# A change to a kernel

A Trainium2 kernel in raw Bass. Each change is traced through the code before it is run; then its result is given, and at the end why.

## The inputs

From the reference program:

~~~python
kernel_name = 'mk_adj_resnorm_d1_adj_64_a9d521'
_drawn_inputs = setup_inputs
def setup_inputs(seed: int = 0):
    np.random.seed(seed)
    _w = jnp.asarray
    def _rec_inputs():
        import jax
        import jax.numpy as jnp
        _gk = jax.random.key(seed)
        x = -9.806e-05 + 1 * jax.random.normal(jax.random.fold_in(_gk, 1), (8192, 64), jnp.float32)
        _a = jax.random.bernoulli(jax.random.fold_in(_gk, 2), 0.000976562, (8192, 8192))
        adj = _a.astype(jnp.int32)
        return x, adj
    x, adj = _rec_inputs()
    def _L0_gnn_setup():
        import jax, jax.numpy as jnp
        import numpy as np
        ALPHA = 0.2
        NEG_BIG = -9000000000000000.0
        key = jax.random.key(seed)
        k1, k2, k3, k4, k5 = jax.random.split(key, 5)
        N, M, F_in, F_out = (8192, 8192, 64, 64)
        item_embs = jax.random.normal(k1, (N, F_in), dtype=jnp.float32)
        entity_embs = jax.random.normal(k2, (M, F_in), dtype=jnp.float32)
        adj = jax.random.randint(k3, (N, M), 0, 2, dtype=jnp.int32)
        W = jax.random.normal(k4, (F_in, F_out), dtype=jnp.float32)
        a = jax.random.normal(k5, (2 * F_out, 1), dtype=jnp.float32)
        return {'item_embs': item_embs, 'entity_embs': entity_embs, 'adj': adj, 'W': W, 'a': a}
    _L0_gnn_all = _L0_gnn_setup()
    _L0_gnn_in = {k: v for k, v in _L0_gnn_all.items() if k in ('entity_embs', 'W', 'a', )}
    del _L0_gnn_all
    return {
        "x": x,
        "adj": adj,
        "L0_gnn_entity_embs": _L0_gnn_in["entity_embs"],
        "L0_gnn_W": _L0_gnn_in["W"],
        "L0_gnn_a": _L0_gnn_in["a"],
    }
def setup_inputs(seed=0):
    import zlib
    import numpy as np
    out = dict(_drawn_inputs(seed))
    spreads = {}
    factors = {}
    for name, (base, spread) in spreads.items():
        noise = np.random.default_rng([zlib.crc32(name.encode()), seed]).standard_normal(out[name].shape)
        drawn = base * np.exp(spread * noise) if base else spread * noise
        out[name] = jnp.asarray(drawn.astype(out[name].dtype))
    for name, factor in factors.items():
        out[name] = (out[name] * factor).astype(out[name].dtype)
    return out
~~~

## The kernel

This version passes the check below.

~~~python
import concourse.bass as bass
from concourse import mybir
from contextlib import ExitStack
def gat_resnorm_kernel(
    nc: bass.Bass,
    x: bass.AP,
    adj: bass.AP,
    ent: bass.AP,
    w: bass.AP,
    a: bass.AP,
    out: bass.AP,
):
    fp32 = mybir.dt.float32
    bf16 = mybir.dt.bfloat16
    ALU = mybir.AluOpType
    ACT = mybir.ActivationFunctionType
    AX = mybir.AxisListType
    P = 128
    N, F = x.shape
    M = ent.shape[0]
    SB = 512
    NB = SB // P
    NS = N // SB
    NT = M // P
    NPAIR = NT // 2
    NC = 4
    QC = M // NC
    CT = QC // P
    LH = 2
    LB = NB // LH
    SLOTS = 6
    TURN = 3
    assert TURN * NC % SLOTS == 0 and NS % TURN == 1
    NQ = NC * NB
    G = 32
    LEAD = 4
    ALPHA = 0.2
    BIG = 2.0 ** 53
    EPS = 1e-5
    CREDIT = 4
    NX = 8
    XP, XO = 8, 6
    NXT = NT // XP
    ND = NT - NXT
    RELU_AHEAD, ADD_AHEAD = 4, 1
    FREE = NX + 1
    assert ND % NX == 0 and ND % LEAD == 0
    GP = 3
    NGP = NPAIR // CREDIT * GP
    x_rows = x.rearrange("(n p) f -> p n f", p=P)
    out_rows = out.rearrange("(n p) f -> p n f", p=P)
    adj_rows = adj.rearrange("(n p) m -> p n m", p=P)
    ent_tiles = ent.rearrange("(t p) f -> p t f", p=P)
    ctx = ExitStack()
    with ctx:
        def sb(name, shape, dt):
            return ctx.enter_context(nc.sbuf_tensor(name, shape, dt))
        def pb(name, shape, dt):
            return ctx.enter_context(nc.psum_tensor(name, shape, dt))
        def sem(name):
            return ctx.enter_context(nc.semaphore(name))
        marks = [sb(f"marks{i}", [P, NB, QC], bf16) for i in range(SLOTS)]
        v_bcast = sb("v_bcast", [P, M], fp32)
        ent_sb = sb("ent_sb", [P, NT, F], fp32)
        expo = sb("expo", [P, NX, SB], fp32)
        relu_x = sb("relu_x", [P, SB], fp32)
        probs = sb("probs", [P, CREDIT, 2, SB], fp32)
        dsum = sb("dsum", [P, 2, SB], fp32)
        w8_bcast = sb("w8_bcast", [P, TURN, SB], fp32)
        hsum = sb("hsum", [P, SB], fp32)
        w8_diag = hsum
        x_sb = sb("x_sb", [P, NB, F], fp32)
        y_a = sb("y_a", [P, NB, F], fp32)
        y_b = sb("y_b", [P, NB, F], fp32)
        d_rows = sb("d_rows", [P, TURN, SB], bf16)
        ident_f = sb("ident_f", [P, P], fp32)
        ident_b = sb("ident_b", [P, P], bf16)
        neg_ident = sb("neg_ident", [P, P], bf16)
        ones_b = sb("ones_b", [P, P], bf16)
        den_sb = sb("den_sb", [2 * G, SB], fp32)
        per_g = sb("per_g", [2 * G, 1], fp32)
        ones_f = sb("ones_f", [P, P], fp32)
        fold = sb("fold", [P, F], fp32)
        v_col = sb("v_col", [P, NT], fp32)
        nv8_col = sb("nv8_col", [P, NT], fp32)
        v8_col = sb("v8_col", [P, NT], fp32)
        v2_col = sb("v2_col", [P, NT], fp32)
        w_col = sb("w_col", [P, N // P], fp32)
        mean_ent = sb("mean_ent", [P, 1, F], fp32)
        w_cur = sb("w_cur", [P, NB], fp32)
        w8_cur = sb("w8_cur", [P, NB], fp32)
        vmax_part = sb("vmax_part", [P, TURN, NB, NC], fp32)
        junk = sb("junk", [P, QC], bf16)
        g_a = sb("g_a", [P, NB], fp32)
        g_b = sb("g_b", [P, NB], fp32)
        g_c = sb("g_c", [P, NB], fp32)
        d_parts = sb("d_parts", [P, NB, 3], bf16)
        e_a = sb("e_a", [P, NB, 1], fp32)
        e_b = sb("e_b", [P, NB, 1], fp32)
        e_flag = sb("e_flag", [P, NB, 1], fp32)
        e_rstd = sb("e_rstd", [P, NB, 1], fp32)
        zero = sb("zero", [P, 1, 1], fp32)
        minus_half = sb("minus_half", [P, NB, 1], fp32)
        x_all = probs[:, :, :, :].rearrange("p a b n -> p (a b n)").rearrange("p (n f) -> p n f", f=F)
        prod = marks[4][:, :, :].rearrange("p b m -> p (b m)").bitcast(fp32).rearrange("p (n f) -> p n f", f=F)
        early = marks[5][:, :, :].rearrange("p b m -> p (b m)").bitcast(fp32)
        w_in = early[0:F, 0:F]
        wT = early[0:F, 64:64 + F]
        a_in = early[0:F, 128:130]
        a_wide = early[0:F, 256:256 + 2 * P].rearrange("p (c n) -> p c n", c=2)
        wa = early[:, 512:512 + 2 * F].rearrange("p (c o f) -> p c o f", c=2, o=1)
        v_rows = early[0:NT, 768:768 + P]
        mean_w = early[:, 1024:1024 + P]
        exp_ps = [pb(f"exp_ps{i}", [P, SB], fp32) for i in range(LEAD)]
        exp_x_ps = pb("exp_x_ps", [P, SB], fp32)
        h_ps = pb("h_ps", [P, SB], fp32)
        epi_ps = pb("epi_ps", [P, NB, P], fp32)
        den_ps = pb("den_ps", [P, SB], fp32)
        misc_ps = epi_ps[:, :, :].rearrange("p b f -> p (b f)")
        adj_loaded = [[sem(f"adj_loaded{i}{h}") for h in range(LH)] for i in range(SLOTS)]
        const_loaded = sem("const_loaded")
        x_all_loaded = sem("x_all_loaded")
        ent_loaded = sem("ent_loaded")
        v_bcast_ps_ready = sem("v_bcast_ps_ready")
        v_bcast_ready = sem("v_bcast_ready")
        x_prod = sem("x_prod")
        pool_const = sem("pool_const")
        pro_dve = sem("pro_dve")
        pro_pe = sem("pro_pe")
        marked = sem("marked")
        maxed = sem("maxed")
        guard_step = sem("guard_step")
        d_rows_ps_ready = sem("d_rows_ps_ready")
        d_rows_ready = sem("d_rows_ready")
        w8_diag_ready = sem("w8_diag_ready")
        w8_ps_ready = sem("w8_ps_ready")
        w8_ready = sem("w8_ready")
        masked = sem("masked")
        expo_ready = sem("expo_ready")
        relu_ready = sem("relu_ready")
        x_exp_ready = sem("x_exp_ready")
        exp_done = sem("exp_done")
        summed = sem("summed")
        pv_done = sem("pv_done")
        h_copied = sem("h_copied")
        epi_ready = sem("epi_ready")
        epi_step = sem("epi_step")
        elu_exp = sem("elu_exp")
        rstd_ready = sem("rstd_ready")
        x_loaded = sem("x_loaded")
        out_stored = sem("out_stored")
        PRO_WA, PRO_V, PRO_ROWS, PRO_DVE = 5, 7, 8, 12
        NGUARD = 11
        NEPI = 16
        def slot(ph, c):
            return (ph * NC + c) % SLOTS
        def loads_of_slot(k, ph, c):
            return k * (TURN * NC // SLOTS) + (ph * NC + c) // SLOTS + 1
        STEP = NT // NQ
        MARK_AHEAD, MAX_AHEAD = 3, 1
        MARK_T, MAX_T = 1, 0
        GUARD_AT = (NQ - MAX_AHEAD - 1) * STEP + MAX_T + 1
        def step(s, k, ph, n):
            if isinstance(s, int) and (s + 1) * NQ + n >= NS * NQ:
                return None
            k, ph = after(k, ph)
            if n >= NQ:
                k, ph = after(k, ph)
            return k, ph, n % NQ
        def without_dve(t):
            return t % XP == XO
        def dve_tile(t):
            return t - (t + XP - 1 - XO) // XP
        def back(t, n):
            d = 0
            while n:
                d += 1
                n -= not without_dve(t - d)
            return d
        def pair_of_gpsimd(pair):
            return pair // CREDIT * GP + min(pair % CREDIT, GP)
        def after(k, ph):
            return (k + (ph + 1) // TURN, (ph + 1) % TURN)
        def superblocks(eng, period):
            period(0, 0, 0, first=True)
            with eng.Fori(0, (NS - 1 - TURN) // TURN) as k:
                for ph in range(1, TURN + 1):
                    period(k * TURN + ph, *after(k, ph - 1))
            for s in range(NS - TURN, NS):
                period(s, s // TURN, s % TURN, last=(s == NS - 1))
        block = ctx.enter_context(nc.Block())
        @block.sync
        def _(sp):
            sp.dma_start(w_in, w).then_inc(const_loaded, 16)
            for c in range(2):
                sp.dma_start(a_in[:, c:c + 1], a[c * F:(c + 1) * F, :]).then_inc(const_loaded, 16)
            sp.dma_start(ent_sb[:, :, :], ent_tiles).then_inc(ent_loaded, 16)
            sp.dma_start(x_all, x_rows).then_inc(x_all_loaded, 16)
            sp.dma_start(x_sb[:, :, :], x_rows[:, 0:NB, :]).then_inc(x_loaded, 16)
            def store(s):
                sp.wait_ge(epi_step, (s + 1) * NEPI)
                sp.dma_start(out_rows[:, bass.ds(s * NB, NB), :], y_b[:, :, :]).then_inc(out_stored, 16)
            with sp.Fori(0, NS - 1) as s:
                store(s)
                sp.dma_start(x_sb[:, :, :], x_rows[:, bass.ds((s + 1) * NB, NB), :]).then_inc(x_loaded, 16)
            store(NS - 1)
            sp.wait_ge(out_stored, 16 * NS)
        @block.gpsimd
        def _(pool):
            def load(s, ph, c):
                for h in range(LH):
                    pool.dma_start(marks[slot(ph, c)][:, h * LB:(h + 1) * LB, :],
                                   adj_rows[:, bass.ds(s * NB + h * LB, LB), c * QC:(c + 1) * QC])\
                        .then_inc(adj_loaded[slot(ph, c)][h], 16)
            pool.memset(ident_f[:, :], 0.0).then_inc(pool_const, 1)
            pool.wait_ge(pool_const, 1)
            pool.affine_select(out=ident_f[:, :], in_=ident_f[:, :], compare_op=ALU.not_equal, fill=1.0,
                               base=0, pattern=[[-1, P]], channel_multiplier=1).then_inc(pool_const, 1)
            pool.memset(ones_f[:, :], 1.0).then_inc(pool_const, 1)
            pool.memset(mean_w, 1.0 / M).then_inc(pool_const, 1)
            pool.memset(ones_b[:, :], 1.0).then_inc(pool_const, 1)
            pool.memset(minus_half[:, :, :], -0.5).then_inc(pool_const, 1)
            pool.memset(per_g[:, :], 1.0 / G).then_inc(pool_const, 1)
            pool.memset(zero[:, :, :], 0.0).then_inc(pool_const, 1)
            pool.memset(d_rows[:, :, :], 0.0).then_inc(pool_const, 1)
            pool.wait_ge(ent_loaded, 16)
            for c in range(NC):
                load(0, 0, c)
            pool.wait_ge(pro_dve, PRO_WA)
            pool.wait_ge(x_all_loaded, 16)
            pool.tensor_tensor(x_all, x_all, wa[:, 0, :, :].broadcast_to([P, N // P, F]), ALU.mult)\
                .then_inc(x_prod, 1)
            pool.wait_ge(pro_dve, PRO_V)
            load(1, 1, 0)
            pool.wait_ge(pro_dve, PRO_DVE)
            pool.wait_ge(pro_pe, 4)
            load(1, 1, 1)
            def period(s, k, ph, first=False, last=False):
                _, ph1 = after(k, ph)
                _, ph2 = after(k, ph1)
                for pair in range(NPAIR):
                    if pair % CREDIT < GP:
                        n = s * NGP + pair_of_gpsimd(pair)
                        pool.wait_ge(exp_done, (s * NPAIR + pair + 1) * 2 + FREE)
                        if pair == 0:
                            if not first:
                                pool.wait_ge(epi_ready, s)
                            pool.tensor_tensor(dsum[:, :, :], probs[:, 0, :, :],
                                               zero[:, :, :].broadcast_to([P, 2, SB]), ALU.add)\
                                .then_inc(summed, 1)
                        else:
                            pool.wait_ge(summed, n + GP)
                            pool.tensor_tensor(dsum[:, :, :], dsum[:, :, :], probs[:, pair % CREDIT, :, :],
                                               ALU.add).then_inc(summed, 1)
                    if pair == 6 and not last:
                        pool.wait_ge(masked, s * NT + CT)
                        load(s + 1, ph1, 2)
                    if pair == 14 and not last:
                        pool.wait_ge(masked, s * NT + 2 * CT)
                        load(s + 1, ph1, 3)
                    if pair == 22 and not last and not (isinstance(s, int) and s == NS - 2):
                        pool.wait_ge(masked, s * NT + 3 * CT)
                        load(s + 2, ph2, 0)
                    if pair == 30 and not last and not (isinstance(s, int) and s == NS - 2):
                        pool.wait_ge(masked, s * NT + 4 * CT)
                        load(s + 2, ph2, 1)
                    if pair == 12 and not first:
                        pool.wait_ge(epi_step, (s - 1) * NEPI + NEPI - 1)
                        pool.tensor_tensor(e_rstd[:, :, :], e_a[:, :, :], minus_half[:, :, :],
                                           ALU.pow).then_inc(rstd_ready, 1)
            pool.sem_inc(summed, GP)
            superblocks(pool, period)
            pool.wait_ge(epi_step, (NS - 1) * NEPI + NEPI - 1)
            pool.tensor_tensor(e_rstd[:, :, :], e_a[:, :, :], minus_half[:, :, :],
                               ALU.pow).then_inc(rstd_ready, 1)
        @block.scalar
        def _(act):
            def mark(k, ph, q):
                c, b = divmod(q, NB)
                if b % LB == 0:
                    act.wait_ge(adj_loaded[slot(ph, c)][b // LB], loads_of_slot(k, ph, c) * 16)
                piece = marks[slot(ph, c)][:, b, :]
                nc.scalar.activation(piece, piece, ACT.Relu, scale=-BIG, bias=BIG).then_inc(marked, 1)
            def copy_d_rows(s, ph):
                act.wait_ge(d_rows_ps_ready, s + 1)
                nc.scalar.activation(d_rows[0:3, ph, :], misc_ps[0:3, :], ACT.Copy).then_inc(d_rows_ready, 1)
            def diag_w8(s):
                act.wait_ge(guard_step, s * NGUARD + 6)
                for b in range(NB):
                    ins = nc.scalar.activation(w8_diag[:, b * P:(b + 1) * P], ident_f[:, :], ACT.Copy,
                                               scale=w8_cur[:, b:b + 1])
                ins.then_inc(w8_diag_ready, 1)
            def copy_w8(s, ph):
                act.wait_ge(w8_ps_ready, s + 1)
                nc.scalar.activation(w8_bcast[:, ph, :], misc_ps[:, :], ACT.Copy).then_inc(w8_ready, 1)
            def copy_h(s):
                act.wait_ge(pv_done, (s + 1) * NPAIR + CREDIT)
                nc.scalar.activation(den_sb[:, :], den_ps[0:2 * G, :], ACT.Copy)
                nc.scalar.activation(hsum[:, :], h_ps[:, :], ACT.Copy).then_inc(h_copied, 1)
            def exp_of_h(s):
                act.wait_ge(epi_step, s * NEPI + 8)
                nc.scalar.activation(y_b[:, :, :], y_b[:, :, :], ACT.Exp).then_inc(elu_exp, 1)
            def period(s, k, ph, first=False, last=False):
                k1, ph1 = after(k, ph)
                for t in range(NT):
                    g = s * NT + t
                    if without_dve(t):
                        act.wait_ge(x_exp_ready, s * NXT + t // XP + 1)
                        exponents, bias = exp_x_ps[:, :], v2_col
                    else:
                        act.wait_ge(expo_ready, s * ND + dve_tile(t) + 1)
                        exponents, bias = expo[:, dve_tile(t) % NX, :], v_col
                    if t % 2 == 0:
                        act.wait_ge(pv_done, s * NPAIR + t // 2 + 1)
                        if t // 2 % CREDIT < GP:
                            act.wait_ge(summed, s * NGP + pair_of_gpsimd(t // 2) + 1)
                    nc.scalar.activation(probs[:, t // 2 % CREDIT, t % 2, :], exponents, ACT.Exp,
                                         bias=bias[:, t:t + 1]).then_inc(exp_done, 1)
                    if t == 2 and not first:
                        copy_h(s - 1)
                    if t == 18 and not first:
                        exp_of_h(s - 1)
                    if without_dve(t + RELU_AHEAD) and t + RELU_AHEAD < NT:
                        nc.scalar.activation(relu_x[:, :], w8_bcast[:, ph, :], ACT.Relu,
                                             bias=v8_col[:, t + RELU_AHEAD:t + RELU_AHEAD + 1])\
                            .then_inc(relu_ready, 1)
                    if t % STEP == MARK_T and step(s, k, ph, MARK_AHEAD + t // STEP):
                        mark(*step(s, k, ph, MARK_AHEAD + t // STEP))
                    if not last:
                        if t == GUARD_AT + 1:
                            copy_d_rows(s + 1, ph1)
                            diag_w8(s + 1)
                        if t == GUARD_AT + 3:
                            copy_w8(s + 1, ph1)
            act.sem_inc(exp_done, FREE)
            for c in range(NC):
                for q in range(c * NB, (c + 1) * NB):
                    mark(0, 0, q)
                for m in range(c * NB, (c + 1) * NB):
                    act.wait_ge(v_bcast_ps_ready, m + 1)
                    nc.scalar.activation(v_bcast[:, m * SB:(m + 1) * SB], exp_ps[m % LEAD][:, :], ACT.Copy)\
                        .then_inc(v_bcast_ready, 1)
            act.wait_ge(pool_const, 9)
            copy_d_rows(0, 0)
            diag_w8(0)
            copy_w8(0, 0)
            for q in range(MARK_AHEAD):
                mark(0, 1, q)
            superblocks(act, period)
            copy_h(NS - 1)
            exp_of_h(NS - 1)
        @block.vector
        def _(dve):
            def chained(ins, semaphore, count):
                ins.then_inc(semaphore, 1)
                dve.wait_ge(semaphore, count)
            dve.wait_ge(pool_const, 9)
            nc.vector.tensor_copy(ident_b[:, :], ident_f[:, :]).then_inc(pro_dve, 1)
            nc.vector.tensor_scalar(neg_ident[:, :], ident_f[:, :], -1.0, None, ALU.mult).then_inc(pro_dve, 1)
            dve.wait_ge(const_loaded, 48)
            for c in range(2):
                ins = nc.vector.tensor_scalar(a_wide[:, c, :], ones_f[0:F, :], a_in[:, c:c + 1], None, ALU.mult)
            ins.then_inc(pro_dve, 1)
            dve.wait_ge(pro_pe, 1)
            nc.vector.tensor_copy(wT, misc_ps[0:F, 0:F]).then_inc(pro_dve, 1)
            dve.wait_ge(pro_pe, 2)
            chained(nc.vector.tensor_copy(wa[:, :, 0, :],
                                          misc_ps[:, 128:128 + 2 * F].rearrange("p (c f) -> p c f", c=2)),
                    pro_dve, 5)
            dve.wait_ge(ent_loaded, 16)
            chained(nc.vector.tensor_tensor(prod, ent_sb[:, :, :], wa[:, 1, :, :].broadcast_to([P, NT, F]), ALU.mult),
                    pro_dve, 6)
            chained(nc.vector.tensor_reduce(v_col[:, :], prod, AX.X, ALU.add), pro_dve, 7)
            dve.wait_ge(pro_pe, 3)
            nc.vector.tensor_copy(v_rows, epi_ps[0:NT, 0, :]).then_inc(pro_dve, 1)
            nc.vector.tensor_scalar(v8_col[:, :], v_col[:, :], 1.0 - ALPHA, None, ALU.mult)
            nc.vector.tensor_scalar(v2_col[:, :], v_col[:, :], ALPHA, None, ALU.mult)
            nc.vector.tensor_scalar(nv8_col[:, :], v_col[:, :], -(1.0 - ALPHA), None, ALU.mult).then_inc(pro_dve, 1)
            nc.vector.tensor_tensor(fold[:, :], ident_f[:, 0:F], ident_f[:, F:2 * F], ALU.add).then_inc(pro_dve, 1)
            def w_and_mean():
                dve.wait_ge(x_prod, 1)
                nc.vector.tensor_reduce(w_col[:, :], x_all, AX.X, ALU.add).then_inc(pro_dve, 1)
                dve.wait_ge(pro_pe, 4)
                chained(nc.vector.tensor_copy(mean_ent[:, 0, :], epi_ps[:, 1, 0:F]), pro_dve, PRO_DVE)
            def row_max(ph, q):
                c, b = divmod(q, NB)
                nc.vector.tensor_tensor_reduce(out=junk[:, :], in0=v_bcast[:, c * QC:(c + 1) * QC],
                                               in1=marks[slot(ph, c)][:, b, :], scale=1.0,
                                               scalar=-3.0e38, op0=ALU.subtract, op1=ALU.max,
                                               accum_out=vmax_part[:, ph, b, c:c + 1]).then_inc(maxed, 1)
            def guard(s, ph):
                n = s * NGUARD
                dve.wait_ge(maxed, (s + 1) * NQ)
                nc.vector.tensor_reduce(g_a[:, :], vmax_part[:, ph, :, :], AX.X, ALU.max).then_inc(guard_step, 1)
                chained(nc.vector.tensor_copy(w_cur[:, :], w_col[:, bass.ds(s * NB, NB)]), guard_step, n + 2)
                chained(nc.vector.tensor_tensor(g_b[:, :], g_a[:, :], w_cur[:, :], ALU.add), guard_step, n + 3)
                chained(nc.vector.scalar_tensor_tensor(out=g_a[:, :], in0=g_b[:, :], scalar=ALPHA, in1=g_b[:, :],
                                                       op0=ALU.mult, op1=ALU.max), guard_step, n + 4)
                chained(nc.vector.scalar_tensor_tensor(out=g_b[:, :], in0=w_cur[:, :], scalar=ALPHA, in1=g_a[:, :],
                                                       op0=ALU.mult, op1=ALU.subtract), guard_step, n + 5)
                chained(nc.vector.tensor_scalar(w8_cur[:, :], w_cur[:, :], 1.0 - ALPHA, None, ALU.mult),
                        guard_step, n + 6)
                chained(nc.vector.tensor_copy(d_parts[:, :, 0], g_b[:, :]), guard_step, n + 7)
                chained(nc.vector.tensor_tensor(g_a[:, :], g_b[:, :], d_parts[:, :, 0], ALU.subtract),
                        guard_step, n + 8)
                chained(nc.vector.tensor_copy(d_parts[:, :, 1], g_a[:, :]), guard_step, n + 9)
                chained(nc.vector.tensor_tensor(g_c[:, :], g_a[:, :], d_parts[:, :, 1], ALU.subtract),
                        guard_step, n + 10)
                chained(nc.vector.tensor_copy(d_parts[:, :, 2], g_c[:, :]), guard_step, n + 11)
            def wide(col):
                return col.broadcast_to([P, NB, F])
            def end_a(s):
                n = s * NEPI
                h, den = epi_ps[:, :, 0:F], epi_ps[:, :, F:F + 1]
                dve.wait_ge(epi_ready, s + 1)
                chained(nc.vector.tensor_scalar(e_flag[:, :, :], den, 0.0, None, ALU.is_equal), epi_step, n + 1)
                chained(nc.vector.tensor_tensor(e_a[:, :, :], den, e_flag[:, :, :], ALU.add), epi_step, n + 2)
                chained(nc.vector.reciprocal(e_b[:, :, :], e_a[:, :, :]), epi_step, n + 3)
                nc.vector.tensor_tensor(y_a[:, :, :], h, wide(e_b[:, :, :]), ALU.mult).then_inc(epi_step, 1)
                if not (isinstance(s, int) and s == 0):
                    dve.wait_ge(out_stored, s * 16)
                chained(nc.vector.tensor_tensor(y_b[:, :, :], mean_ent[:, :, :].broadcast_to([P, NB, F]),
                                                wide(e_flag[:, :, :]), ALU.mult), epi_step, n + 5)
                chained(nc.vector.tensor_tensor(y_a[:, :, :], y_a[:, :, :], y_b[:, :, :], ALU.add), epi_step, n + 6)
                dve.wait_ge(x_loaded, (s + 1) * 16)
                chained(nc.vector.tensor_tensor(y_a[:, :, :], y_a[:, :, :], x_sb[:, :, :], ALU.add), epi_step, n + 7)
                chained(nc.vector.tensor_scalar(y_b[:, :, :], y_a[:, :, :], 0.0, None, ALU.min), epi_step, n + 8)
            def end_b(s):
                n = s * NEPI
                dve.wait_ge(elu_exp, s + 1)
                chained(nc.vector.scalar_tensor_tensor(out=y_a[:, :, :], in0=y_a[:, :, :], scalar=0.0,
                                                       in1=y_b[:, :, :], op0=ALU.max, op1=ALU.add), epi_step, n + 9)
                chained(nc.vector.scalar_tensor_tensor(out=y_a[:, :, :], in0=y_a[:, :, :], scalar=-1.0,
                                                       in1=x_sb[:, :, :], op0=ALU.add, op1=ALU.add), epi_step, n + 10)
                chained(nc.vector.tensor_reduce(e_a[:, :, 0], y_a[:, :, :], AX.X, ALU.add), epi_step, n + 11)
                chained(nc.vector.scalar_tensor_tensor(out=y_a[:, :, :], in0=wide(e_a[:, :, :]), scalar=-1.0 / F,
                                                       in1=y_a[:, :, :], op0=ALU.mult, op1=ALU.add), epi_step, n + 12)
                chained(nc.vector.tensor_tensor(y_b[:, :, :], y_a[:, :, :], y_a[:, :, :], ALU.mult), epi_step, n + 13)
                chained(nc.vector.tensor_reduce(e_b[:, :, 0], y_b[:, :, :], AX.X, ALU.add), epi_step, n + 14)
                chained(nc.vector.tensor_scalar(e_a[:, :, :], e_b[:, :, :], 1.0 / F, EPS, ALU.mult, ALU.add),
                        epi_step, n + 15)
            def end_c(s):
                n = s * NEPI
                dve.wait_ge(rstd_ready, s + 1)
                nc.vector.tensor_tensor(y_b[:, :, :], y_a[:, :, :], wide(e_rstd[:, :, :]), ALU.mult)\
                    .then_inc(epi_step, 1)
            def period(s, k, ph, first=False, last=False):
                k1, ph1 = after(k, ph)
                for t in range(NT):
                    g = s * NT + t
                    if t == 0:
                        dve.wait_ge(w8_ready, s + 1)
                    n = MAX_AHEAD + t // STEP
                    maximum = step(s, k, ph, n) if t % STEP == MAX_T else None
                    if maximum:
                        dve.wait_ge(marked, (s + 1) * NQ + n + 1)
                        dve.wait_ge(maxed, (s + 1) * NQ + n)
                    if not without_dve(t):
                        dve.wait_ge(masked, g + 1)
                        dve.wait_ge(exp_done, g - back(t, NX) + 1 + FREE)
                        nc.vector.scalar_tensor_tensor(out=expo[:, dve_tile(t) % NX, :], in0=w8_bcast[:, ph, :],
                                                       scalar=nv8_col[:, t:t + 1],
                                                       in1=exp_ps[dve_tile(t) % LEAD][:, :],
                                                       op0=ALU.max, op1=ALU.add).then_inc(expo_ready, 1)
                    if maximum:
                        row_max(*maximum[1:])
                    if not first:
                        if t == 12:
                            end_a(s - 1)
                        if t == 20:
                            end_b(s - 1)
                        if t == 28:
                            end_c(s - 1)
                    if not last and t == GUARD_AT:
                        guard(s + 1, ph1)
            for n in range(NQ + MAX_AHEAD):
                if n % NB == 0 and n < NQ:
                    dve.wait_ge(v_bcast_ready, n + NB)
                dve.wait_ge(marked, n + 1)
                if n:
                    dve.wait_ge(maxed, n)
                row_max(n // NQ, n % NQ)
                if n == NQ - NB:
                    w_and_mean()
                if n == NQ - 1:
                    guard(0, 0)
            superblocks(dve, period)
            end_a(NS - 1)
            end_b(NS - 1)
            end_c(NS - 1)
        @block.tensor
        def _(pe):
            pe.wait_ge(pool_const, 9)
            pe.wait_ge(const_loaded, 48)
            nc.tensor.matmul(misc_ps[0:F, 0:F], w_in, ident_f[0:F, 0:F], start=True, stop=True).then_inc(pro_pe, 1)
            pe.wait_ge(pro_dve, 4)
            for c in range(2):
                mm = nc.tensor.matmul(misc_ps[:, 128 + c * F:128 + (c + 1) * F], a_wide[:, c, :], wT,
                                      start=True, stop=True)
            mm.then_inc(pro_pe, 1)
            pe.wait_ge(pro_dve, 7)
            nc.tensor.matmul(epi_ps[0:NT, 0, :], v_col[:, :], ident_f[:, :], start=True, stop=True)\
                .then_inc(pro_pe, 1)
            pe.wait_ge(pro_dve, PRO_ROWS)
            for t in range(NT):
                m = t // NB
                if t % NB == 0 and m >= LEAD:
                    pe.wait_ge(v_bcast_ready, m - LEAD + 1)
                mm = nc.tensor.matmul(exp_ps[m % LEAD][:, t % NB * P:(t % NB + 1) * P],
                                      ident_f[0:NT, t:t + 1].broadcast_to([NT, P]), v_rows,
                                      start=True, stop=True)
                if t % NB == NB - 1:
                    mm.then_inc(v_bcast_ps_ready, 1)
            for t in range(NT):
                mm = nc.tensor.matmul(epi_ps[:, 1, 0:F], mean_w, ent_sb[:, t, :], start=(t == 0), stop=(t == NT - 1))
            mm.then_inc(pro_pe, 1)
            def mask(s, ph, t, wait=True):
                if without_dve(t):
                    if wait and not (isinstance(s, int) and s == 0 and t < XP):
                        pe.wait_ge(exp_done, s * NT + t - XP + 1 + FREE)
                elif wait:
                    pe.wait_ge(expo_ready, s * ND + dve_tile(t) - LEAD + 1)
                if t == 0:
                    pe.wait_ge(d_rows_ready, s + 1)
                bank = exp_x_ps if without_dve(t) else exp_ps[dve_tile(t) % LEAD]
                nc.tensor.matmul(bank[:, :], ones_b[:, :], d_rows[:, ph, :], start=True, stop=True,
                                 skip_group_check=True)
                for b in range(NB):
                    mm = nc.tensor.matmul(bank[:, b * P:(b + 1) * P], marks[slot(ph, t // CT)][:, b, t % CT * P:(t % CT + 1) * P],
                                          neg_ident[:, :], start=False, stop=True,
                                          skip_group_check=True)
                mm.then_inc(masked, 1)
            def add_relu(s, t):
                pe.wait_ge(relu_ready, s * NXT + t // XP + 1)
                nc.tensor.matmul(exp_x_ps[:, :], ident_f[:, :], relu_x[:, :], start=False, stop=True,
                                 skip_group_check=True).then_inc(x_exp_ready, 1)
            def weighted(s, pair):
                pe.wait_ge(exp_done, (s * NPAIR + pair + 1) * 2 + FREE)
                for i in range(2):
                    mm = nc.tensor.matmul(h_ps[i * F:(i + 1) * F, :], ent_sb[:, 2 * pair + i, :],
                                          probs[:, pair % CREDIT, i, :], start=(pair == 0), stop=(pair == NPAIR - 1),
                                          skip_group_check=True)
                if pair % CREDIT >= GP:
                    for i in range(2):
                        mm = nc.tensor.matmul(den_ps[i * G:(i + 1) * G, :], ones_f[:, 0:G],
                                              probs[:, pair % CREDIT, i, :], start=(pair == GP),
                                              stop=(pair == NPAIR - 1), skip_group_check=True)
                mm.then_inc(pv_done, 1)
            def guard_rows(s):
                pe.wait_ge(guard_step, s * NGUARD + 11)
                if not (isinstance(s, int) and s == 0):
                    pe.wait_ge(w8_ready, s)
                for b in range(NB):
                    mm = nc.tensor.matmul(misc_ps[0:3, b * P:(b + 1) * P], d_parts[:, b, :], ident_b[:, :],
                                          start=True, stop=True)
                mm.then_inc(d_rows_ps_ready, 1)
            def guard_w8(s):
                pe.wait_ge(d_rows_ready, s + 1)
                pe.wait_ge(w8_diag_ready, s + 1)
                nc.tensor.matmul(misc_ps[:, :], ones_f[:, :], w8_diag[:, :], start=True, stop=True)\
                    .then_inc(w8_ps_ready, 1)
            def turn(s):
                pe.wait_ge(h_copied, s + 1)
                pe.wait_ge(summed, (s + 1) * NGP + GP)
                if not (isinstance(s, int) and s == 0):
                    pe.wait_ge(epi_step, s * NEPI)
                for b in range(NB):
                    nc.tensor.matmul(epi_ps[:, b, 0:F], hsum[:, b * P:(b + 1) * P], fold[:, :],
                                     start=True, stop=True)
                    for i in range(2):
                        nc.tensor.matmul(epi_ps[:, b, F:F + 1], dsum[:, i, b * P:(b + 1) * P],
                                              ones_f[:, 0:1], start=(i == 0), stop=False)
                    mm = nc.tensor.matmul(epi_ps[:, b, F:F + 1], den_sb[:, b * P:(b + 1) * P], per_g[:, :],
                                          start=False, stop=True)
                mm.then_inc(epi_ready, 1)
            def period(s, k, ph, first=False, last=False):
                k1, ph1 = after(k, ph)
                for t in range(NT):
                    if t + LEAD < NT:
                        mask(s, ph, t + LEAD)
                    elif not last:
                        mask(s + 1, ph1, t + LEAD - NT)
                    if t == 1 and not first:
                        weighted(s - 1, NPAIR - 1)
                    if t % 2 == 1 and t > 1:
                        if t == 3 and not first:
                            pe.wait_ge(h_copied, s)
                        weighted(s, t // 2 - 1)
                    if without_dve(t + ADD_AHEAD) and t + ADD_AHEAD < NT:
                        add_relu(s, t + ADD_AHEAD)
                    if t == 5 and not first:
                        turn(s - 1)
                    if not last and t == GUARD_AT + 1:
                        guard_rows(s + 1)
                    if not last and t == GUARD_AT + 2:
                        guard_w8(s + 1)
            pe.sem_inc(pv_done, CREDIT)
            pe.wait_ge(pro_dve, PRO_DVE)
            guard_rows(0)
            guard_w8(0)
            pe.wait_ge(v_bcast_ready, NT // NB)
            for t in range(LEAD):
                mask(0, 0, t, wait=False)
            superblocks(pe, period)
            weighted(NS - 1, NPAIR - 1)
            turn(NS - 1)
_INS = ["x", "adj", "L0_gnn_entity_embs", "L0_gnn_W", "L0_gnn_a"]
def kernel(**inputs):
    import numpy as _np
    import concourse.bacc as _bacc
    from concourse import mybir as _mybir
    from concourse.bass_utils import run_bass_kernel_spmd as _run
    nc = _bacc.Bacc("TRN2", target_bir_lowering=False, num_devices=1)
    arrays, args = {}, []
    for name in _INS:
        a = _np.ascontiguousarray(inputs[name])
        arrays[f"in_{name}_dram"] = a
        args.append(nc.dram_tensor(f"in_{name}_dram", a.shape, _mybir.dt.from_np(a.dtype), kind="ExternalInput").ap())
    shape = tuple(inputs["x"].shape)
    out = nc.dram_tensor("out_0_dram", shape, _mybir.dt.float32, kind="ExternalOutput").ap()
    gat_resnorm_kernel(nc, *args, out)
    r = _run(nc, [arrays], core_ids=[0])
    return r.results[0]["out_0_dram"]
~~~

## The check

Each version is built for the chip and then run in the instruction-level simulator with its race detector on. The run must end, and the outputs must be finite and agree with the reference within bounds. A version can fail by a data race, a semaphore race, a deadlock, NaN or inf, wrong values, a read of memory that it has not written, or a refusal by the build. The simulator fills memory that was never written with NaN and refuses most reads of bytes that still belong to an earlier tile.

## Change 1, to the kernel above

~~~diff
--- before.py
+++ after.py
@@ -146,12 +146,15 @@
         epi_ready = sem("epi_ready")
         epi_step = sem("epi_step")
         elu_exp = sem("elu_exp")
-        rstd_ready = sem("rstd_ready")
+        pool_epi_step = sem("pool_epi_step")
         x_loaded = sem("x_loaded")
         out_stored = sem("out_stored")
         PRO_WA, PRO_V, PRO_ROWS, PRO_DVE = 5, 7, 8, 12
         NGUARD = 11
-        NEPI = 16
+        NEPI = 9
+        NPOOL, POOL_H, POOL_SUM = 9, 4, 7
+        DIVIDE_AT, MOMENTS_AT = 12, 32
+        H_AT, EXP_AT, SUM_AT, NORM_AT = 8, 22, 12, 18
         def slot(ph, c):
             return (ph * NC + c) % SLOTS
         def loads_of_slot(k, ph, c):
@@ -198,7 +201,7 @@
             sp.dma_start(x_all, x_rows).then_inc(x_all_loaded, 16)
             sp.dma_start(x_sb[:, :, :], x_rows[:, 0:NB, :]).then_inc(x_loaded, 16)
             def store(s):
-                sp.wait_ge(epi_step, (s + 1) * NEPI)
+                sp.wait_ge(pool_epi_step, (s + 1) * NPOOL)
                 sp.dma_start(out_rows[:, bass.ds(s * NB, NB), :], y_b[:, :, :]).then_inc(out_stored, 16)
             with sp.Fori(0, NS - 1) as s:
                 store(s)
@@ -235,6 +238,34 @@
             pool.wait_ge(pro_dve, PRO_DVE)
             pool.wait_ge(pro_pe, 4)
             load(1, 1, 1)
+            def chained(ins, count):
+                ins.then_inc(pool_epi_step, 1)
+                pool.wait_ge(pool_epi_step, count)
+            def rows_of(col):
+                return col.broadcast_to([P, NB, F])
+            def h_and_x(s):
+                n = s * NPOOL
+                pool.wait_ge(epi_step, s * NEPI + 4)
+                if not (isinstance(s, int) and s == 0):
+                    pool.wait_ge(out_stored, s * 16)
+                chained(pool.tensor_tensor(y_b[:, :, :], mean_ent[:, :, :].broadcast_to([P, NB, F]),
+                                           rows_of(e_flag[:, :, :]), ALU.mult), n + 1)
+                chained(pool.tensor_tensor(y_a[:, :, :], y_a[:, :, :], y_b[:, :, :], ALU.add), n + 2)
+                pool.wait_ge(x_loaded, (s + 1) * 16)
+                chained(pool.tensor_tensor(y_a[:, :, :], y_a[:, :, :], x_sb[:, :, :], ALU.add), n + 3)
+                pool.tensor_scalar(y_b[:, :, :], y_a[:, :, :], 0.0, None, ALU.min).then_inc(pool_epi_step, 1)
+            def elu_and_x(s):
+                n = s * NPOOL
+                pool.wait_ge(elu_exp, s + 1)
+                chained(pool.tensor_scalar(y_a[:, :, :], y_a[:, :, :], 0.0, -1.0, ALU.max, ALU.add), n + 5)
+                chained(pool.tensor_tensor(y_a[:, :, :], y_a[:, :, :], y_b[:, :, :], ALU.add), n + 6)
+                pool.tensor_tensor(y_a[:, :, :], y_a[:, :, :], x_sb[:, :, :], ALU.add).then_inc(pool_epi_step, 1)
+            def normalise(s):
+                n = s * NPOOL
+                pool.wait_ge(epi_step, (s + 1) * NEPI)
+                chained(pool.tensor_tensor(e_rstd[:, :, :], e_a[:, :, :], minus_half[:, :, :], ALU.pow), n + 8)
+                pool.tensor_tensor(y_b[:, :, :], y_a[:, :, :], rows_of(e_rstd[:, :, :]), ALU.mult)\
+                    .then_inc(pool_epi_step, 1)
             def period(s, k, ph, first=False, last=False):
                 _, ph1 = after(k, ph)
                 _, ph2 = after(k, ph1)
@@ -264,15 +295,17 @@
                     if pair == 30 and not last and not (isinstance(s, int) and s == NS - 2):
                         pool.wait_ge(masked, s * NT + 4 * CT)
                         load(s + 2, ph2, 1)
-                    if pair == 12 and not first:
-                        pool.wait_ge(epi_step, (s - 1) * NEPI + NEPI - 1)
-                        pool.tensor_tensor(e_rstd[:, :, :], e_a[:, :, :], minus_half[:, :, :],
-                                           ALU.pow).then_inc(rstd_ready, 1)
-            pool.sem_inc(summed, GP)
+                    if not first:
+                        if pair == H_AT:
+                            h_and_x(s - 1)
+                        if pair == SUM_AT:
+                            elu_and_x(s - 1)
+                        if pair == NORM_AT:
+                            normalise(s - 1)
             superblocks(pool, period)
-            pool.wait_ge(epi_step, (NS - 1) * NEPI + NEPI - 1)
-            pool.tensor_tensor(e_rstd[:, :, :], e_a[:, :, :], minus_half[:, :, :],
-                               ALU.pow).then_inc(rstd_ready, 1)
+            h_and_x(NS - 1)
+            elu_and_x(NS - 1)
+            normalise(NS - 1)
         @block.scalar
         def _(act):
             def mark(k, ph, q):
@@ -298,7 +331,7 @@
                 nc.scalar.activation(den_sb[:, :], den_ps[0:2 * G, :], ACT.Copy)
                 nc.scalar.activation(hsum[:, :], h_ps[:, :], ACT.Copy).then_inc(h_copied, 1)
             def exp_of_h(s):
-                act.wait_ge(epi_step, s * NEPI + 8)
+                act.wait_ge(pool_epi_step, s * NPOOL + POOL_H)
                 nc.scalar.activation(y_b[:, :, :], y_b[:, :, :], ACT.Exp).then_inc(elu_exp, 1)
             def period(s, k, ph, first=False, last=False):
                 k1, ph1 = after(k, ph)
@@ -318,7 +351,7 @@
                                          bias=bias[:, t:t + 1]).then_inc(exp_done, 1)
                     if t == 2 and not first:
                         copy_h(s - 1)
-                    if t == 18 and not first:
+                    if t == EXP_AT and not first:
                         exp_of_h(s - 1)
                     if without_dve(t + RELU_AHEAD) and t + RELU_AHEAD < NT:
                         nc.scalar.activation(relu_x[:, :], w8_bcast[:, ph, :], ACT.Relu,
@@ -409,40 +442,25 @@
                 chained(nc.vector.tensor_copy(d_parts[:, :, 2], g_c[:, :]), guard_step, n + 11)
             def wide(col):
                 return col.broadcast_to([P, NB, F])
-            def end_a(s):
+            def divide(s):
                 n = s * NEPI
                 h, den = epi_ps[:, :, 0:F], epi_ps[:, :, F:F + 1]
                 dve.wait_ge(epi_ready, s + 1)
+                if not (isinstance(s, int) and s == 0):
+                    dve.wait_ge(pool_epi_step, s * NPOOL)
                 chained(nc.vector.tensor_scalar(e_flag[:, :, :], den, 0.0, None, ALU.is_equal), epi_step, n + 1)
                 chained(nc.vector.tensor_tensor(e_a[:, :, :], den, e_flag[:, :, :], ALU.add), epi_step, n + 2)
                 chained(nc.vector.reciprocal(e_b[:, :, :], e_a[:, :, :]), epi_step, n + 3)
                 nc.vector.tensor_tensor(y_a[:, :, :], h, wide(e_b[:, :, :]), ALU.mult).then_inc(epi_step, 1)
-                if not (isinstance(s, int) and s == 0):
-                    dve.wait_ge(out_stored, s * 16)
-                chained(nc.vector.tensor_tensor(y_b[:, :, :], mean_ent[:, :, :].broadcast_to([P, NB, F]),
-                                                wide(e_flag[:, :, :]), ALU.mult), epi_step, n + 5)
-                chained(nc.vector.tensor_tensor(y_a[:, :, :], y_a[:, :, :], y_b[:, :, :], ALU.add), epi_step, n + 6)
-                dve.wait_ge(x_loaded, (s + 1) * 16)
-                chained(nc.vector.tensor_tensor(y_a[:, :, :], y_a[:, :, :], x_sb[:, :, :], ALU.add), epi_step, n + 7)
-                chained(nc.vector.tensor_scalar(y_b[:, :, :], y_a[:, :, :], 0.0, None, ALU.min), epi_step, n + 8)
-            def end_b(s):
+            def moments(s):
                 n = s * NEPI
-                dve.wait_ge(elu_exp, s + 1)
-                chained(nc.vector.scalar_tensor_tensor(out=y_a[:, :, :], in0=y_a[:, :, :], scalar=0.0,
-                                                       in1=y_b[:, :, :], op0=ALU.max, op1=ALU.add), epi_step, n + 9)
-                chained(nc.vector.scalar_tensor_tensor(out=y_a[:, :, :], in0=y_a[:, :, :], scalar=-1.0,
-                                                       in1=x_sb[:, :, :], op0=ALU.add, op1=ALU.add), epi_step, n + 10)
-                chained(nc.vector.tensor_reduce(e_a[:, :, 0], y_a[:, :, :], AX.X, ALU.add), epi_step, n + 11)
+                dve.wait_ge(pool_epi_step, s * NPOOL + POOL_SUM)
+                chained(nc.vector.tensor_reduce(e_a[:, :, 0], y_a[:, :, :], AX.X, ALU.add), epi_step, n + 5)
                 chained(nc.vector.scalar_tensor_tensor(out=y_a[:, :, :], in0=wide(e_a[:, :, :]), scalar=-1.0 / F,
-                                                       in1=y_a[:, :, :], op0=ALU.mult, op1=ALU.add), epi_step, n + 12)
-                chained(nc.vector.tensor_tensor(y_b[:, :, :], y_a[:, :, :], y_a[:, :, :], ALU.mult), epi_step, n + 13)
-                chained(nc.vector.tensor_reduce(e_b[:, :, 0], y_b[:, :, :], AX.X, ALU.add), epi_step, n + 14)
-                chained(nc.vector.tensor_scalar(e_a[:, :, :], e_b[:, :, :], 1.0 / F, EPS, ALU.mult, ALU.add),
-                        epi_step, n + 15)
-            def end_c(s):
-                n = s * NEPI
-                dve.wait_ge(rstd_ready, s + 1)
-                nc.vector.tensor_tensor(y_b[:, :, :], y_a[:, :, :], wide(e_rstd[:, :, :]), ALU.mult)\
+                                                       in1=y_a[:, :, :], op0=ALU.mult, op1=ALU.add), epi_step, n + 6)
+                chained(nc.vector.tensor_tensor(y_b[:, :, :], y_a[:, :, :], y_a[:, :, :], ALU.mult), epi_step, n + 7)
+                chained(nc.vector.tensor_reduce(e_b[:, :, 0], y_b[:, :, :], AX.X, ALU.add), epi_step, n + 8)
+                nc.vector.tensor_scalar(e_a[:, :, :], e_b[:, :, :], 1.0 / F, EPS, ALU.mult, ALU.add)\
                     .then_inc(epi_step, 1)
             def period(s, k, ph, first=False, last=False):
                 k1, ph1 = after(k, ph)
@@ -465,12 +483,10 @@
                     if maximum:
                         row_max(*maximum[1:])
                     if not first:
-                        if t == 12:
-                            end_a(s - 1)
-                        if t == 20:
-                            end_b(s - 1)
-                        if t == 28:
-                            end_c(s - 1)
+                        if t == DIVIDE_AT:
+                            divide(s - 1)
+                        if t == MOMENTS_AT:
+                            moments(s - 1)
                     if not last and t == GUARD_AT:
                         guard(s + 1, ph1)
             for n in range(NQ + MAX_AHEAD):
@@ -485,9 +501,8 @@
                 if n == NQ - 1:
                     guard(0, 0)
             superblocks(dve, period)
-            end_a(NS - 1)
-            end_b(NS - 1)
-            end_c(NS - 1)
+            divide(NS - 1)
+            moments(NS - 1)
         @block.tensor
         def _(pe):
             pe.wait_ge(pool_const, 9)
~~~

### Trace

1. The diff in order.
 - Semaphores: `rstd_ready` is replaced by `pool_epi_step`; `NEPI` goes from 16 to 9, and `NPOOL, POOL_H, POOL_SUM = 9, 4, 7` and the positions `H_AT, EXP_AT, SUM_AT, NORM_AT = 8, 22, 12, 18` appear.
 - `store` waits on `pool_epi_step`.
 - GpSimd gains `h_and_x`, `elu_and_x`, `normalise` over `y_a`, `y_b`, `x_sb`, `mean_ent`, `e_flag`, `e_a`, `e_rstd`.
 - In the GpSimd period the `pow` block at pair 12 goes and three calls come in. The line `pool.sem_inc(summed, GP)` after `period` is deleted. The tail after `superblocks` changes.
 - ScalarE `exp_of_h` waits on `pool_epi_step` and moves to t == 22.
 - VectorE `end_a/b/c` become `divide` (t 12) and `moments` (t 32).

2. Constants: NT = 64, NPAIR = 32, CREDIT = 4, GP = 3, NGP = 32 // 4 * 3 = 24, NX = 8, FREE = 9, NS = 16.

3. New semaphore counts. Is `NEPI` 9 consistent? `divide` increments 4 times (n+1, n+2, n+3, then the y_a product). `moments` chains n+5, n+6, n+7, n+8 and then one final increment, giving 9. `h_and_x` gives 3 chained plus 1 = 4 = POOL_H, `elu_and_x` 3 more = 7 = POOL_SUM, `normalise` 2 more = 9 = NPOOL. The totals agree, and `store` at `(s + 1) * NPOOL` follows the last y_b write.

4. Operands of the new GpSimd instructions: `y_a`, `y_b`, `x_sb`, `mean_ent`, `e_flag`, `e_a`, `e_rstd`, `minus_half` are all SBUF fp32. None is PSUM, which the Trainium skill's GPSIMD page forbids. The PSUM reads `h, den` stay on VectorE in `divide`. `mean_ent` is written by VectorE before `PRO_DVE` = 12, and GpSimd has `pool.wait_ge(pro_dve, PRO_DVE)` before the periods. Nothing is refused here on the printed lines.

5. Reuse of the epilogue buffers. Does `divide(s)` overwrite `e_flag`, `e_a` or `y_a` while GpSimd still reads superblock s-1? `dve.wait_ge(pool_epi_step, s * NPOOL)` comes before the first write, so that closes. y_b against the outgoing DMA: `pool.wait_ge(out_stored, s * 16)` precedes the first y_b write. `moments` reads y_a after count 7, when the last y_a write on GpSimd is complete; `normalise` waits `(s + 1) * NEPI`. `x_sb` is reloaded only after `store`, whose count 9 follows the reads at n+3 and n+7. ScalarE's exponential rewrites y_b between counts 4 and `elu_exp`, and GpSimd's y_b read at n+6 follows `elu_exp`.

6. The deleted line. `pool.sem_inc(summed, GP)` stood just before `superblocks(pool, period)` and gave `summed` three initial credits. Does another line supply them now? The `then_inc(summed, 1)` on the two `dsum` additions are the only remaining increments of `summed`; ScalarE has `act.sem_inc(exp_done, FREE)` and TensorE has `pe.sem_inc(pv_done, CREDIT)`, each for another semaphore. So `summed` starts the first period at 0.

7. Who waits on `summed`, and were the thresholds lowered by 3? They were not; the diff touches none of them:
 - ScalarE: `act.wait_ge(summed, s * NGP + pair_of_gpsimd(t // 2) + 1)`.
 - GpSimd: `pool.wait_ge(summed, n + GP)`.
 - TensorE `turn`: `pe.wait_ge(summed, (s + 1) * NGP + GP)`.

8. First trip on ScalarE, s = 0, t = 0. `without_dve(0)` is false (0 % 8 is not 6), so it waits `expo_ready >= 1`. The masks for t = 0..3 are issued with `wait=False`. VectorE at t = 0 needs `masked >= 1` and `exp_done >= 0 - back(0, 8) + 1 + 9`. `back(0, 8)` counts steps down past t = -2 (which is 6 mod 8), giving 9, so the threshold is 1, met by `exp_done` = 9. `expo_ready` reaches 1. Then t % 2 == 0: `pv_done >= 1` is met by the 4 credits. Since 0 % 4 < 3, the wait is `summed >= 0 + 0 + 1 = 1`. `summed` is 0, so ScalarE stops before its first exponential.

9. First trip on GpSimd, s = 0, pair = 0. `pool.wait_ge(exp_done, (0 + 0 + 1) * 2 + FREE)` is `exp_done >= 11`. The initial credits are 9, and the next two increments come from ScalarE's exponentials at t = 0 and t = 1. ScalarE is blocked on `summed >= 1`, whose only increment is the `dsum` addition behind this GpSimd wait. The two engines wait on each other. Nothing else in the code increments either semaphore, so the cycle is closed on every schedule.

10. Do the other engines get out? VectorE goes on until its `exp_done` threshold exceeds 9 or `masked` runs out; TensorE's `weighted(0, 0)` needs `exp_done >= 11` too. They drain into waits as well, and no store is ever issued.

11. Even with the first wait passed, pair 1 on GpSimd would need `summed >= 1 + 3 = 4` when only the pair 0 addition has completed, so `summed` is 1. `turn(0)` would need 27 with only 24 additions in superblock 0, and the pair 0 addition of superblock 1 waits for `epi_ready`. Each is a further stop from the same missing line.

12. Middle trip of the new placements, with credits assumed, for completeness. GpSimd at pair 12 waits `elu_exp`; ScalarE reaches t = 22 needing at most the t = 20 wait, pair 10: `summed >= 24s + 9`, which with 3 credits is 6 additions in the superblock, pairs up to 6. That is already done by pair 12. GpSimd pair 18 waits for `moments` at t = 32, while VectorE waits only for count 7 from pair 12. No second cycle is visible here.

13. Could something fail before the stop? The prologue is unchanged and the new epilogue functions run only from superblock 1 on, so their accesses are never reached. The riskiest certain item is step 9: `summed` at 0 against `>= 1` and `exp_done` at 9 against `>= 11`. A deadlock in the first superblock is forecast.

Verdict before the run: it deadlocks (chance of passing: 2 in 100).

### Result

The version deadlocked.

~~~text
DeadlockException: Deadlock detected!
simulate(): machine quiescent with 44 timeline(s) still parked — deadlock:
  core 0 I-11611: parked on SemWait { wait: SyncWait { sync_type: semaphore, id: 140, ant_name: Some("pool_epi_step"), wait_mode: sem_ge_reg, wait_value: None, wait_reg: Some("SP_tmp_65") }, receive_overhead_ns: 0 }
  core 0 I-121: parked on SemWait { wait: SyncWait { sync_type: semaphore, id: 133, ant_name: Some("exp_done"), wait_mode: sem_ge_imm, wait_value: Some(11), wait_reg: None }, receive_overhead_ns: 35 }
  core 0 I-1711: parked on SemWait { wait: SyncWait { sync_type: semaphore, id: 134, ant_name: Some("summed"), wait_mode: sem_ge_imm, wait_value: Some(1), wait_reg: None }, receive_overhead_ns: 8 }
  core 0 I-4220: parked on SemWait { wait: SyncWait { sync_type: semaphore, id: 121, ant_name: Some("marked"), wait_mode: sem_ge_imm, wait_value: Some(20), wait_reg: None }, receive_overhead_ns: 11 }
  core 0 I-6781: parked on SemWait { wait: SyncWait { sync_type: semaphore, id: 133, ant_name: Some("exp_done"), wait_mode: sem_ge_imm, wait_value: Some(11), wait_reg: None }, receive_overhead_ns: 29 }
[cut]
~~~

## Trying a fix

Steps 6 to 9 found it: `summed` stays at 0, so ScalarE's parked wait for at least 1 and GpSimd's parked `exp_done` wait for 11, against 9 credits, close the cycle. A repair must restore `pool.sem_inc(summed, GP)` before `superblocks(pool, period)`; the message's tail is cut.

~~~diff
--- before.py
+++ after.py
@@ -303,4 +303,5 @@
                         if pair == NORM_AT:
                             normalise(s - 1)
+            pool.sem_inc(summed, GP)
             superblocks(pool, period)
             h_and_x(NS - 1)
~~~

Three credits meet every unchanged threshold on `summed`: ScalarE passes its first waits, `exp_done` reaches 11, and `turn` again counts 24 additions plus 3. The new risk is the epilogue that now runs for the first time. Its handoffs at 4, 7 and 9 on `pool_epi_step` and at 4 and 9 on `epi_step` order both the buffers and the later increments, and pair 12 needs only exponentials that ScalarE can reach. A pass is likely. Chance of passing: 93 in 100.

The patched version passed the check.

The run confirms the cause and the forecast: with the three credits back, the check passes, though the patched version was not run on a chip. The patch cures the fault, adds no order beyond what the unchanged thresholds expect, and gives up no part of the change. The new epilogue ran through every superblock and its `pool_epi_step` handoffs held. Restoring the line is not the only possible mend, as the try's "must" suggests: taking `GP` off each threshold on `summed`, and dropping those waits that fall to 0 or below, would give the same order.

## Why change 1 failed

The deciding rule comes from the code: a wait whose only increment lies behind it in a cycle never ends. Before the change, the initial credits on `summed` opened that cycle by letting the first exponentials run ahead of the first `dsum` addition. A chip would hang too: the Trainium skill's page on debugging hangs names an unsatisfiable set of semaphore waits as a cause (not run).

The trace in hindsight. The forecast before the first run was right; steps 6 to 9 decided it.

Step 10 is false in "until its `exp_done` threshold exceeds 9 or `masked` runs out". VectorE passes t = 7 with `masked` at 8 and stops at t = 8 on `marked` (1 + 3) + 16 = 20, while 19 stand. Its `exp_done` threshold there is only 9.

Step 12 is false in "needing at most the t = 20 wait". At t = 22 ScalarE also waits for `x_exp_ready`, for `pv_done` at 32s + 12 and, in `exp_of_h`, for `pool_epi_step`. Its words "VectorE waits only for count 7" hold for `moments` alone: to reach that call VectorE must also pass the t = 32 waits, among them `masked` and `exp_done`, each at 64s + 33. The step's conclusion, that no second cycle is visible, is borne out by the patched version.

The failing run ended in superblock 0, so the epilogue accesses of steps 4, 5 and 12 were first exercised by the patched version, which passed.

To carry over. When a change replaces a block next to a semaphore's initial credit, list every increment of that semaphore left in the code, and run the first wait of each engine on it from its true starting value.
